# A change to a kernel

A Trainium2 kernel in Tile. Each change is traced through the code before it is run; then its result is given, and at the end why.

## The inputs

From the reference program:

~~~python
kernel_name = 'mk_conv_seq_d4_conv_nchw512_24daa1'
~~~

The reference program's inputs, by name, type and shape:

~~~text
x: float32 [2, 512, 32, 32]
L0_conv_bn1_g: float32 [512]
L0_conv_bn1_b: float32 [512]
L0_conv_bn2_g: float32 [512]
L0_conv_bn2_b: float32 [512]
L0_conv_qw: float32 [8, 64, 64]
L0_conv_kw: float32 [8, 64, 64]
L0_conv_vw: float32 [8, 64, 64]
L0_conv_out_w: float32 [512, 512]
L0_conv_out_b: float32 [512]
L0_conv_off_dw_w: float32 [64, 1, 6, 6]
L0_conv_off_dw_b: float32 [64]
L0_conv_off_pw_w: float32 [2, 64]
L0_conv_cpb_w1: float32 [2, 128]
L0_conv_cpb_b1: float32 [128]
L0_conv_cpb_w2: float32 [128, 128]
L0_conv_cpb_b2: float32 [128]
L0_conv_cpb_w3: float32 [128, 1]
L0_conv_cpb_b3: float32 [1]
L0_conv_mlp_w1: float32 [2048, 512]
L0_conv_mlp_b1: float32 [2048]
L0_conv_mlp_w2: float32 [512, 2048]
L0_conv_mlp_b2: float32 [512]
L1_conv_dw_w: float32 [256, 1, 3, 3]
L1_conv_dw_b: float32 [256]
L1_conv_pw_w: float32 [512, 256, 1, 1]
L1_conv_pw_b: float32 [512]
L1_conv_off_w: float32 [18, 512, 3, 3]
L1_conv_off_b: float32 [18]
L1_conv_dc_w: float32 [512, 512, 3, 3]
L1_conv_dc_b: float32 [512]
L1_conv_ln_g: float32 [512]
L1_conv_ln_b: float32 [512]
L1_conv_a_dw_w: float32 [256, 1, 3, 3]
L1_conv_a_dw_b: float32 [256]
L1_conv_a_pw_w: float32 [512, 256, 1, 1]
L1_conv_a_pw_b: float32 [512]
L2_conv_wq: float32 [64, 512]
L2_conv_bq: float32 [64]
L2_conv_wk: float32 [64, 512]
L2_conv_bk: float32 [64]
L2_conv_wv: float32 [512, 512]
L2_conv_bv: float32 [512]
L2_conv_gamma: float32 [1]
L3_conv_gn_scale: float32 [512]
L3_conv_gn_bias: float32 [512]
L3_conv_W_qkv: float32 [512, 1536]
L3_conv_b_qkv: float32 [1536]
L3_conv_W_out: float32 [512, 512]
L3_conv_b_out: float32 [512]
~~~

## The kernel

This version passes the check below. Parts that the changes do not touch are left out, as marked.

~~~python
import math
from contextlib import ExitStack
import numpy as np
import concourse.bass as bass
import concourse.tile as tile
from concourse import mybir
F32 = mybir.dt.float32
AF = mybir.ActivationFunctionType
ALU = mybir.AluOpType
AX = mybir.AxisListType
PSUM = bass.MemoryType.PSUM
B = 2
C = 512
CC = 4
HW = 1024
NP = 8
# ... lines 17 to 32 left out
    at, n = {}, 0
    for name, a in parts:
        at[name] = (n, a.shape[1])
# ... lines 36 to 43 left out
def constants():
    p = np.arange(128)
    px, py = (p % 32).astype(np.float32), (p // 32).astype(np.float32)
# ... lines 47 to 51 left out
    line = (2.0 * np.arange(32, dtype=np.float32) / np.float32(31) - 1.0).astype(np.float32)
    groups = np.zeros((128, 128), np.float32)
# ... lines 54 to 56 left out
    taps = np.zeros((HW, 9, 2), np.float32)
# ... lines 58 to 60 left out
    taps = taps.reshape(8, 128, 18).transpose(1, 0, 2).reshape(128, 144)
    parts = [
# ... lines 63 to 72 left out
    packed, at = _pack(parts)
    return packed, at, taps
def layouts(i):
    f = np.float32
    z = np.zeros
    parts = []
# ... lines 79 to 86 left out
        parts.append((name, np.concatenate([_twice(halves[0]), _twice(halves[1])], axis=1)))
# ... lines 88 to 105 left out
    cst, cst_at, taps = constants()
# ... lines 107 to 121 left out
    dc_w = np.asarray(i["L1_conv_dc_w"]).reshape(C, CC, 128, 9).transpose(2, 3, 1, 0)
    qkv = np.asarray(i["L3_conv_W_qkv"]).reshape(C, 8, 3, 64)
    arrays = {
        "x": np.asarray(i["x"]).reshape(B, C, HW),
        "vec": vec,
        "cst": cst,
        "taps": taps,
# ... lines 129 to 137 left out
        "pw_w": _rows(np.asarray(i["L1_conv_pw_w"]).reshape(C, 256).T),
        "a_pw_w": _rows(np.asarray(i["L1_conv_a_pw_w"]).reshape(C, 256).T),
# ... lines 140 to 145 left out
        "bv_row": np.asarray(i["L2_conv_bv"]).reshape(1, C),
        "w_qkv": np.stack([_rows(qkv[:, :, s].reshape(C, C)) for s in range(3)], axis=1),
        "b_v_row": b_qkv[:, 2].reshape(1, C),
        "w_out": _rows(i["L3_conv_W_out"]),
    }
    return {k: np.ascontiguousarray(v) for k, v in arrays.items()}, vec_at, cst_at
class Net:
# ... lines 153 to 158 stand in the diff
        self.cst_t = self.load("cst", self.keep, self.nc.gpsimd)
    def load_x(self):
        for b in range(B):
            for cc in range(CC):
                queue = (self.nc.sync, self.nc.gpsimd)[cc % 2]
                rows = slice(128 * cc, 128 * cc + 128)
                queue.dma_start(out=self.x[:, b, cc, :], in_=self.ins["x"][b, rows, :])
    def load(self, name, pool, queue=None):
        src = self.ins[name]
        t = pool.tile(list(src.shape), F32, name=name + "_t", tag=name)
        (queue or self.nc.sync).dma_start(out=t, in_=src)
        return t
    def load_row(self, name, pool):
        src = self.ins[name]
        t = pool.tile([128, src.shape[1]], F32, name=name + "_t", tag=name)
        self.nc.gpsimd.dma_start(out=t, in_=src.partition_broadcast(128))
        return t
    def vec(self, name, i=0, rows=slice(None)):
        at = self.vec_at[name][0] + i
        return self.vec_t[rows, at : at + 1]
    def vecs(self, name):
        at, n = self.vec_at[name]
        return self.vec_t[:, at : at + n]
    def cst(self, name, rows=slice(None)):
        at, n = self.cst_at[name]
# ... lines 184 to 191 stand in the diff
    for i, _ in enumerate(main):
        if i >= first and (i - first) % every == 0:
            next(aside, None)
    for _ in aside:
        pass
def layers0and1(net):
    nc = net.nc
    bn = 1.0 / math.sqrt(1.0 + 1e-5)
    s2 = net.keep.tile([128, CC], F32, name="s2", tag="s2")
    nc.vector.tensor_scalar(s2, net.vecs("bn2_g"), bn, None, ALU.mult)
    with ExitStack() as later:
        scores = ExitStack()
        sim_pool = net.pool(scores, "l0_sim", side="right")
        simT = sim_pool.tile([128, NP, HW], F32, name="simT", tag="simT")
        vbd = sim_pool.tile([128, NP, 128], F32, name="vbd", tag="vbd")
        with ExitStack() as l0a:
# ... lines 208 to 212 left out
            dram = net.pool(l0a, "cpb_dram", space=bass.MemoryType.DRAM)
# ... lines 214 to 216 left out
            parts = queries_keys_values(net, bn, simT, q_flat, q_pad, kbd, vbd, feat, first)
            nc.sync.dma_start(out=w2, in_=net.ins["w2"])
            biased_scores(net, q_pad, kbd, feat, w2, simT, first, parts)
        later.enter_context(net.tc.manual_schedule(engines={mybir.EngineType.PE}))
        with ExitStack() as l0b:
            mlp = Mlp(net, l0b, s2)
            out_w = net.load("out_w", net.pool(scores, "out_w", side="right"))
            soft = net.pool(scores, "att_tmp", 2, side="right")
            with ExitStack() as ctx:
                ps = net.psum(ctx, "att_ps", 4)
                for _ in softmax_values(net, 0, simT, vbd, soft, ps):
                    pass
            mlp.open_psum(l0b)
            with ExitStack() as ctx:
                ps = net.psum(ctx, "att_ps1", 1)
                project(net, 0, simT, out_w, mlp.bank)
                weave(mlp.run(0), softmax_values(net, 1, simT, vbd, soft, ps), 1, 3)
                project(net, 1, simT, out_w, mlp.bank)
# ... lines 235 to 248 stand in the diff
    for i in (2 * p, 2 * p + 1):
        parts[i, kh] = []
        for a in range(2):
            t = pool.tile([128, 32, 32], F32, name="ab", tag=f"ab{a}")
            flat = t.rearrange("p j i -> p (j i)")
            r = 16 * a + i
            nc.sync.dma_start(
                out=flat, in_=feat[r : r + 1, HW * kh : HW * kh + HW].partition_broadcast(128)
            )
            bias = net.vec("cpb_b1") if a == 0 else 0.0
            nc.scalar.activation(flat, flat, AF.Identity, bias=bias, scale=net.vec("cpb_w1", a))
            parts[i, kh].append(t)
    return parts
ON_TENSOR = 11
def queries_keys_values(net, bn, simT, q_flat, q_pad, kbd, vbd, feat, first):
    nc, x = net.nc, net.x
    ident = net.cst("ident")
    xnT = simT.rearrange("p (b q) (h c) -> p b (q h) c", b=B, c=C)
    with ExitStack() as ctx:
        w = net.pool(ctx, "qkv_w")
        ps = net.psum(ctx, "qkv_ps", 8)
# ... lines 270 to 279 left out
        def bank(name):
            return ps.tile([128, 512], F32, name=name, tag="ps")
        with ExitStack() as part:
            tmp = net.pool(part, "qkv_x", 2)
# ... lines 284 to 288 left out
            for p in range(NP):
# ... lines 290 to 303 left out
                for q in range(2):
                    pt = bank("pt")
# ... lines 306 to 314 left out
            pd = bank("pd")
            acc = tmp.tile([128, NP, 72], F32, name="off_acc", tag="off_acc", bufs=1)
            rows = acc.rearrange("p n (y x) -> p (n y) x", x=8)
# ... lines 318 to 341 left out
        with ExitStack() as part:
# ... lines 343 to 355 left out
            for r in range(4):
                rows = slice(32 * r, 32 * r + 32)
# ... lines 358 to 366 left out
            parts = tmp.tile([128, 2, 16, 32], F32, name="signed", tag="signed")
# ... lines 368 to 387 left out
            rows = feat[:, :]
# ... lines 389 to 399 left out
            def away(h, a, neg_at):
                t = tmp.tile([128, 512], F32, name="away", tag="away", bufs=4)
                nc.scalar.activation(t, grids[2 * h + a][0], AF.Abs, bias=neg_at, scale=32.0 / 7.0)
                return t
            def near(t, out):
# ... lines 405 to 416 left out
            for c in range(8):
                wts = []
# ... lines 419 to 422 left out
                    wt = tmp.tile([128, 512], F32, name="wts", tag="wts", bufs=4)
# ... lines 424 to 476 left out
def biased_scores(net, q_pad, kbd, feat, w2, simT, first, parts):
    nc = net.nc
    with ExitStack() as ctx:
        small = net.pool(ctx, "cpb_w", 1)
# ... lines 481 to 515 left out
        def second_layer(pair):
# ... lines 517 to 530 left out
            lo = lows.tile([128, HW], F32, name="lo", tag="lo")
            nc.scalar.activation(lo, phs[0], AF.Relu, bias=b2_lo)
            hi = highs.tile([128, HW], F32, name="hi", tag="hi")
# ... lines 534 to 559 left out
        groups = [(p, j) for p in range(NP) for j in range(0, 64, 2)]
        pending = None
        sim = None
        for p, j in groups:
# ... lines 564 to 567 left out
            sums = []
# ... lines 569 to 583 left out
def softmax_values(net, b, simT, vbd, tmp, ps):
    nc = net.nc
    ident = net.cst("ident")
    def banks(name):
        return ps.tile([128, HW], F32, name=name, tag="two")
    def attention(p):
        pt = banks("pt").rearrange("p (h j) -> p h j", j=64)
# ... lines 591 to 614 left out
        at = tmp.tile([128, HW], F32, name="at", tag="at")
        nc.scalar.copy(at, pb)
        return at
    def product(p, at):
        po = banks("po")
        for n in range(2):
            nc.tensor.matmul(
                po[:, half(n)], lhsT=vbd[:, p, :], rhs=at[:, half(n)], start=True, stop=True
            )
        nc.vector.tensor_copy(simT[:, p, :], po)
    first = CC * b
    ahead = attention(first)
    yield
    for p in range(first, first + CC):
        now = ahead
        if p + 1 < first + CC:
            ahead = attention(p + 1)
            yield
        at = values(p, now)
        yield
        product(p, at)
        yield
def project(net, b, simT, out_w, bank):
    nc, x = net.nc, net.x
    for oc in range(CC):
        for n in range(2):
            po = bank("po")
            for k in range(CC):
                nc.tensor.matmul(
                    po,
                    lhsT=out_w[:, k, 128 * oc : 128 * oc + 128],
                    rhs=simT[:, CC * b + k, half(n)],
# ... lines 647 to 649 left out
            xt = x[:, b, oc, half(n)]
            nc.vector.scalar_tensor_tensor(xt, po, net.vec("out_b", oc), xt, ALU.add, ALU.add)
class Mlp:
    LAG = 2
# ... lines 654 to 661 stand in the diff
        self.ps = self.net.psum(ctx, "mlp_ps", 2)
    def bank(self, name):
        return self.ps.tile([128, 512], F32, name=name, tag="ps")
    def run(self, b):
        net, nc, x = self.net, self.net.nc, self.net.x
        for n in range(2):
            xn = self.xp.tile([128, CC, 512], F32, name="xn2", tag="xn2")
            for cc in range(CC):
                nc.vector.tensor_scalar(
                    xn[:, cc, :],
                    x[:, b, cc, half(n)],
                    self.s2[:, cc : cc + 1],
                    net.vec("bn2_b", cc),
                    ALU.mult,
                    ALU.add,
                )
            accs = [
# ... lines 679 to 681 left out
            def add(m):
                for oc in range(CC):
                    nc.tensor.matmul(
                        accs[oc],
# ... lines 686 to 690 left out
            for m in range(16):
# ... lines 692 to 700 left out
                h = self.hp.tile([128, 512], F32, name="h", tag="h")
                nc.scalar.activation(h, ph, AF.Gelu, bias=net.vec("mlp_b1", m))
                hs.append(h)
                if m >= self.LAG:
                    add(m - self.LAG)
                yield
            for m in range(16 - self.LAG, 16):
                add(m)
            for oc in range(CC):
                xt = x[:, b, oc, half(n)]
                nc.vector.scalar_tensor_tensor(
                    xt, accs[oc], net.vec("mlp_b2", oc), xt, ALU.add, ALU.add
                )
SHIFTS = (35, 36, 69, 70)
FIRSTS = 34 * 30 + 31
# ... lines 716 to 725 stand in the diff
        )
# ... lines 727 to 739 stand in the diff
        self.corners[b] = corners
        dw = tmp.tile([128, 2, 32, 32], F32, name="dw", tag="dw")
        for cc in range(2):
            nc.scalar.copy(
# ... lines 744 to 746 left out
            for t in range(9):
                ky, kx = divmod(t, 3)
                view = self.x_pad[:, ky : ky + 32, kx : kx + 32]
                if t == 0:
                    nc.vector.tensor_scalar(
                        acc, view, net.vec("dw", 9 * cc), net.vec("dw_b", cc), ALU.mult, ALU.add
                    )
                else:
# ... lines 755 to 760 stand in the diff
        flat = dw.rearrange("p c y x -> p c (y x)")
# ... lines 762 to 768 stand in the diff
                        lhsT=self.pw_w[:, k, 128 * oc : 128 * oc + 128],
                        rhs=flat[:, k, half(n)],
                        start=(k == 0),
                        stop=(k == 1),
                    )
                d = d_pad[:, oc, 1 + 16 * n : 17 + 16 * n, 1:33]
                nc.scalar.activation(
                    d,
                    pd.rearrange("p (y x) -> p y x", x=32),
# ... lines 778 to 780 left out
                nc.vector.bn_stats(stats[:, n, :], d)
                yield
            mv = tmp.tile([128, 2], F32, name="mv", tag="mv", bufs=2)
            nc.vector.bn_aggr(mv, stats)
            rstd = tmp.tile([128, 1], F32, name="rstd", tag="rstd", bufs=2)
            nc.vector.tensor_scalar(rstd, mv[:, 1:2], 1e-5, None, ALU.add)
            nc.scalar.activation(rstd, rstd, AF.Sqrt)
            nc.vector.reciprocal(rstd, rstd)
# ... lines 789 to 812 stand in the diff
                    nc.tensor.matmul(
                        po[32 * n : 32 * n + 18, :].rearrange("p (y x) -> p y x", x=32),
                        lhsT=self.off_w[:, cc, t, :],
                        rhs=d_pad[:, cc, 16 * n + ky : 16 * n + ky + 16, kx : kx + 32],
                        start=(t == 0 and cc == 0),
# ... lines 818 to 824 stand in the diff
            rows = slice(32 * n, 32 * n + 18)
            nc.vector.tensor_scalar(
                pos[:, n, :], po[rows, :], net.vec("off_b", rows=rows), None, ALU.add
            )
        yield
        self.samples(b, pos, bank)
    def channel_gate(self, b, bank):
        net, nc, x, tmp = self.net, self.net.nc, self.net.x, self.tmp
        gate = self.small.tile([128, CC], F32, name="gate", tag="gate")
        self.gate[b] = gate
        pooled = tmp.tile([128, 2, 2], F32, name="pooled", tag="pooled")
        for cc in range(2):
# ... lines 837 to 839 left out
            nc.vector.tensor_scalar(
                pooled[:, cc, 1:2], pooled[:, cc, 1:2], 1.0 / HW, None, ALU.mult
            )
            nc.vector.tensor_scalar(
# ... lines 844 to 847 left out
                ALU.mult,
# ... lines 849 to 851 left out
        for oc in range(CC):
# ... lines 853 to 861 left out
        nc.vector.tensor_tensor(
            gs,
            pg[:, : 2 * CC].rearrange("p (c t) -> p c t", t=2),
            net.vecs("a_pw_b").unsqueeze(2).to_broadcast([128, CC, 2]),
# ... lines 866 to 869 left out
    def samples(self, b, pos, bank):
        net, nc, tmp = self.net, self.net.nc, self.tmp
        ident = net.cst("ident")
        idx = self.small.tile([128, 8, 9], mybir.dt.int32, name="idx", tag="idx")
        wts = self.small.tile([128, 8, 9, 4], F32, name="wts", tag="wts")
        self.idx[b], self.wts[b] = idx, wts
        pp = bank("pp")
        for c in range(8):
            n, at = divmod(128 * c, 512)
            nc.tensor.transpose(
# ... lines 880 to 887 stand in the diff
        )
        inside, first, above = new("inside"), new("first"), new("above")
        whole = new("whole", mybir.dt.int32)
        nc.vector.tensor_scalar(inside, at, 0.0, 30.0, ALU.max, ALU.min)
        nc.vector.tensor_copy(whole, inside)
        nc.vector.tensor_copy(first, whole)
        nc.vector.tensor_tensor(above, first, inside, ALU.is_gt)
        nc.vector.tensor_tensor(first, first, above, ALU.subtract)
        row = tmp.tile([128, 8, 9], F32, name="row", tag="row")
        nc.vector.scalar_tensor_tensor(
# ... lines 898 to 908 stand in the diff
        for k in range(4):
            dy, dx = divmod(k, 2)
            nc.vector.tensor_tensor(
# ... lines 912 to 923 stand in the diff
        self.ps_acc = net.psum(ctx, "df_acc", 1)
        self.ps_t = net.psum(ctx, "df_t", 2)
        self.ps_s = net.psum(ctx, "df_s", 1)
        self.kept = {}
        for k in range(self.KEPT):
# ... lines 929 to 973 stand in the diff
                    self.ps_acc.tile([128, 512], F32, name="acc", tag=f"acc{oc}")
# ... lines 975 to 981 stand in the diff
                        accs[oc],
                        lhsT=w[:, cc, 128 * oc : 128 * oc + 128],
                        rhs=now[:, cc, :],
                        start=(k == 0 and cc == 0),
# ... lines 986 to 1000 stand in the diff
        dc = self.tmp.tile([128, CC, 512], F32, name="dc", tag="dc")
# ... lines 1002 to 1008 stand in the diff
            )
# ... lines 1010 to 1019 stand in the diff
            )
            yield
        rstd = self.tmp.tile([128, 512], F32, name="rstd", tag="rstd")
# ... lines 1023 to 1028 stand in the diff
            nc.scalar.activation(
                t, t, AF.Sigmoid, bias=net.vec("ln_b", oc), scale=net.vec("ln_g", oc)
            )
            nc.vector.tensor_tensor(
                t.rearrange("p (y x) -> p y x", x=32),
                t.rearrange("p (y x) -> p y x", x=32),
                d_pad[:, oc, 1 + 16 * n : 17 + 16 * n, 1:33],
                ALU.mult,
# ... lines 1037 to 1042 stand in the diff
    nc.vector.tensor_scalar(out, z, 0.0, 10.0, ALU.max, ALU.mult)
    nc.vector.tensor_tensor(out, out, e, ALU.add)
class Linear:
    def __init__(self, net, ctx, **kw):
        self.net, nc = net, net.nc
        w = net.pool(ctx, "l2_w", **kw)
        self.tmp = net.pool(ctx, "l2_tmp", 1, **kw)
        self.wk, self.wv, self.wq = (net.load(n, w) for n in ("wk", "wv", "wq"))
        self.bk, self.bv = net.load_row("bk_row", w), net.load_row("bv_row", w)
        self.ones = w.tile([128, 64], F32, name="ones2", tag="ones2")
        nc.gpsimd.memset(self.ones, 1.0)
    def run(self, b, bank, kv_bank):
        net, nc, x, tmp = self.net, self.net.nc, self.net.x, self.tmp
        pk = bank("pk")
        for t in range(8):
# ... lines 1058 to 1065 left out
            if t % 2 == 1:
                yield
# ... lines 1068 to 1105 left out
        nc.scalar.copy(kv, pkv[:64, :])
        ksum = tmp.tile([64, 64], F32, name="ksum", tag="ksum")
        nc.vector.tensor_scalar(ksum, pks[:64, :64], 1e-10, None, ALU.add)
        yield
        for n in range(2):
            pq = bank("pq2")
            for cc in range(CC):
                nc.tensor.matmul(
                    pq[:64, :],
                    lhsT=self.wq[:, cc, :],
                    rhs=x[:, b, cc, half(n)],
# ... lines 1117 to 1121 left out
            nc.vector.tensor_scalar(
                qf, pq[:64, :], net.vec("bq", rows=slice(0, 64)), None, ALU.add
            )
            delu(nc, qf, eq, qf)
            yield
            pn = bank("pn")
            nc.tensor.matmul(pn[:64, :], lhsT=ksum, rhs=qf, start=True, stop=True)
            norm = tmp.tile([64, 512], F32, name="norm", tag="norm")
            nc.vector.reciprocal(norm, pn[:64, :])
            nc.vector.scalar_tensor_tensor(
                qf, norm, net.vec("gamma", rows=slice(0, 64)), qf, ALU.mult, ALU.mult
            )
            yield
            for oc in range(CC):
                pa = bank("pa")
                nc.tensor.matmul(
                    pa, lhsT=kv[:, 128 * oc : 128 * oc + 128], rhs=qf, start=True, stop=True
                )
# ... lines 1140 to 1145 stand in the diff
        nc = net.nc
        w = net.pool(ctx, "l3_w")
        self.act = net.pool(ctx, "l3_act", 1)
        self.small = net.pool(ctx, "l3_small", 2)
        self.w_q, self.w_k, self.w_v = (
# ... lines 1151 to 1157 stand in the diff
        nc.vector.tensor_scalar(self.b_q, net.vecs("b_q"), 64**-0.5, None, ALU.mult)
        self.h, self.v, self.qk = {}, {}, {}
# ... lines 1160 to 1196 stand in the diff
                x[:, b, cc, :],
                mul[:, cc : cc + 1],
                add[:, cc : cc + 1],
# ... lines 1200 to 1206 stand in the diff
        self.v[b] = v
        for t in range(8):
            pv = bank("pv3")
            for k in range(CC):
                nc.tensor.matmul(
                    pv,
                    lhsT=h[:, k, 128 * t : 128 * t + 128],
                    rhs=self.w_v[:, k, :],
# ... lines 1215 to 1217 left out
                if k < CC - 1:
                    yield
            nc.vector.tensor_tensor(v[:, t, :], pv, self.b_v, ALU.add)
            yield
    def queries_keys(self, b, hp, bank):
        net, nc, h = self.net, self.net.nc, self.h[b]
        for s in range(2):
            out = self.act.tile([128, HW], F32, name="qk", tag=f"qk{s}", bufs=(B * CC, CC)[s])
            self.qk[b, hp, s] = out
            for n in range(2):
                pq = bank("pq3")
                for k in range(CC):
                    nc.tensor.matmul(
                        pq,
                        lhsT=(self.w_q, self.w_k)[s][:, k, 128 * hp : 128 * hp + 128],
                        rhs=h[:, k, half(n)],
# ... lines 1234 to 1236 left out
                    if k < CC - 1:
                        yield
                if s == 0:
                    nc.scalar.activation(
# ... lines 1241 to 1244 left out
                        scale=64**-0.5,
# ... lines 1246 to 1252 left out
        net, nc, x = self.net, self.net.nc, self.net.x
        for oc in range(CC):
# ... lines 1255 to 1272 left out
        net = self.net
        self.tmp = net.pool(ctx, "l3_tmp", 2)
        self.ps_l = net.psum(ctx, "l3_logits", 2)
        self.ps_t = net.psum(ctx, "l3_turn", 2)
        self.ps_o = net.psum(ctx, "l3_out", 1)
    def heads(self, work, fill):
        net, nc = self.net, self.net.nc
        ident = net.cst("ident")
# ... lines 1281 to 1303 left out
        def weigh(b, hp, s0, aTs):
            po = self.ps_o.tile([128, 256], F32, name="po3", tag="po3")
# ... lines 1306 to 1323 left out
        ahead = probabilities(*work[0])
        for at, (b, hp, s0) in enumerate(work):
            now = ahead
            if at + 1 < len(work):
                ahead = probabilities(*work[at + 1])
            if at % 2 == 0:
                aTs = [
                    self.tmp.tile([128, 8, 256], F32, name="aT", tag="aT", bufs=4)
                    for _ in range(2)
                ]
            for g in range(4):
                e, aT = now[g // 2], aTs[g // 2]
                pt = self.ps_t.tile([128, 512], F32, name="pt3", tag="pt3")
                for c in range(4):
                    k = 4 * (g % 2) + c
                    nc.tensor.transpose(
                        pt[:, 128 * c : 128 * c + 128], e[:, 128 * k : 128 * k + 128], ident
# ... lines 1341 to 1343 left out
                src = pt.rearrange("p (c s) -> p c s", s=128)
                if g == 0:
                    nc.vector.tensor_copy(dst, src)
                else:
                    nc.scalar.copy(dst, src)
                next(weighing, None)
                if fill:
                    steps, other, count = fill[0]
                    done += 1
                    for _ in range(done * count // (4 * steps) - (done - 1) * count // (4 * steps)):
                        next(other, None)
                    if done == 4 * steps:
                        for _ in other:
                            pass
                        fill.pop(0)
                        done = 0
            if at % 2 == 1:
                for _ in weighing:
                    pass
# ... lines 1363 to 1371 stand in the diff
        att = Attention(net, ctx)
        with ExitStack() as l2:
            linear = Linear(net, l2)
            ps = net.psum(l2, "l2_ps", 3)
            ps_kv = net.psum(l2, "l2_kv", 1)
            ps_x = net.psum(l2, "l3_ps", 3)
            def bank(name):
                return ps.tile([128, 512], F32, name=name, tag="ps")
            def kv_bank(name):
# ... lines 1381 to 1392 stand in the diff
            return ps_f.tile([128, 512], F32, name=name, tag="fill")
        first = [(0, hp, s0) for hp in range(CC) for s0 in range(0, HW, 128)]
        second = [
            (1, hp, 512 * n + s0) for n in range(2) for hp in range(CC) for s0 in range(0, 512, 128)
        ]
        def nothing():
            yield
        def output(n):
            if n == 0:
# ... lines 1402 to 1408 stand in the diff
            (4, att.queries_keys(1, 3, spare), 16),
            (8, chain(*(output(n) for n in range(2))), 32),
            (2, nothing(), 1),
            (14, att.project(1, 0, out, spare), 16),
        ]
        att.heads(first + second, fill)
        for _ in att.project(1, 1, out, spare):
            pass
def program(tc, ins, out, vec_at, cst_at):
    with ExitStack() as ctx:
        net = Net(ctx, tc, ins, vec_at, cst_at)
        layers0and1(net)
        layers2and3(net, out)
def kernel(**inputs):
    import concourse.bacc as _bacc
    from concourse.bass_utils import run_bass_kernel_spmd as _run
    arrays, vec_at, cst_at = layouts(inputs)
    nc = _bacc.Bacc("TRN2", target_bir_lowering=False, num_devices=1)
    ins = {
        k: nc.dram_tensor(f"in_{k}_dram", a.shape, mybir.dt.from_np(a.dtype), kind="ExternalInput").ap()
        for k, a in arrays.items()
    }
    out = nc.dram_tensor("out_dram", (B, C, HW), F32, kind="ExternalOutput").ap()
# ... lines 1432 to 1434 left out
    return r.results[0]["out_dram"].reshape(B, C, 32, 32)
~~~

## The check

Each version is built for the chip and then run in the instruction-level simulator with its race detector on. The run must end, and the outputs must be finite and agree with the reference within bounds. A version can fail by a data race, a semaphore race, a deadlock, NaN or inf, wrong values, a read of memory that it has not written, or a refusal by the build. The simulator fills memory that was never written with NaN and refuses most reads of bytes that still belong to an earlier tile. Tile gives a tile its slot at its first write; tiles of one tag take their slots in the order in which the code first writes them, while other ready work may be reordered; a deadlock over slots is found when the kernel is built.

## Change 1, to the kernel above

~~~diff
--- before.py
+++ after.py
@@ -153,6 +153,7 @@
     def __init__(self, ctx, tc, ins, vec_at, cst_at):
         self.tc, self.nc, self.ins = tc, tc.nc, ins
         self.vec_at, self.cst_at = vec_at, cst_at
+        self.terms = {}
         self.keep = ctx.enter_context(tc.tile_pool(name="keep", bufs=1))
         self.x = self.keep.tile([128, B, CC, HW], F32, name="x_all", tag="x_all")
         self.vec_t = self.load("vec", self.keep)
@@ -184,8 +185,14 @@
         return self.cst_t[rows, at : at + n]
     def pool(self, ctx, name, bufs=1, **kw):
         return ctx.enter_context(self.tc.tile_pool(name=name, bufs=bufs, **kw))
+    def bank(self, ctx, name):
+        ps = self.psum(ctx, name)
+        return lambda tile: ps.tile([128, 512], F32, name=tile, tag=name)
     def psum(self, ctx, name, bufs=1, **kw):
         return ctx.enter_context(self.tc.tile_pool(name=name, bufs=bufs, space=PSUM, **kw))
+def chain(*parts):
+    for part in parts:
+        yield from part
 def half(n):
     return slice(512 * n, 512 * n + 512)
 def weave(main, aside, first=0, every=1):
@@ -235,14 +242,30 @@
             scores.close()
             features = Features(net, later)
             with ExitStack() as ctx:
-                ps = net.psum(ctx, "ft_ps0", 2)
-                weave(mlp.run(1), features.run(0, ps), 4, 1)
+                bank, turn = (net.bank(ctx, n) for n in ("ft_ps0", "ft_ps1"))
+                weave(mlp.run(1), features.run(0, bank, turn, False), 4, 1)
         with ExitStack() as l1:
             deform = Deform(net, l1, features)
+            convolution = deform.run()
+            def image():
+                for _ in range(72):
+                    yield next(convolution)
             with ExitStack() as ctx:
-                ps = net.psum(ctx, "ft_ps1", 1)
-                weave(deform.run(0), features.run(1, ps), 10, 2)
-            for _ in deform.run(1):
+                bank = net.bank(ctx, "ft_ps2")
+                weave(image(), features.run(1, bank, deform.spare, True), 2, 1)
+            features.own.close()
+            linear = Linear(net, l1, side="right")
+            kv_bank = net.bank(l1, "l2_kv")
+            aside = chain(
+                linear.run(0, deform.spare, kv_bank),
+                group_norm_terms(net, linear.tmp, 0, deform.spare),
+            )
+            for i, _ in enumerate(image()):
+                if i >= 14 and i % 2 == 0:
+                    next(aside, None)
+            for _ in deform.tail:
+                next(aside, None)
+            for _ in aside:
                 pass
 def first_layer(net, pool, feat, p, kh):
     nc, parts = net.nc, {}
@@ -654,8 +677,8 @@
     def __init__(self, net, ctx, s2):
         self.net, self.s2 = net, s2
         w = net.pool(ctx, "mlp_w")
-        self.xp = net.pool(ctx, "mlp_x", 2)
-        self.hp = net.pool(ctx, "mlp_h", self.LAG + 3)
+        self.xp = net.pool(ctx, "mlp_x", 1)
+        self.hp = net.pool(ctx, "mlp_h", self.LAG + 2)
         self.w1, self.w2 = net.load("mlp_w1", w), net.load("mlp_w2", w)
     def open_psum(self, ctx):
         self.acc = self.net.psum(ctx, "mlp_acc", 1)
@@ -716,10 +739,14 @@
 class Features:
     def __init__(self, net, ctx):
         self.net, nc = net, net.nc
-        w = net.pool(ctx, "ft_w", side="right")
-        self.tmp = net.pool(ctx, "ft_tmp", side="right")
         self.small = net.pool(ctx, "ft_small", B, side="right")
-        self.ctx = ctx
+        self.ones = self.small.tile([128, 128], F32, name="ones", tag="ones", bufs=1)
+        nc.gpsimd.memset(self.ones, 1.0 / C)
+        self.got = net.pool(ctx, "df_got", 4, side="right")
+        self.pads = [net.pool(ctx, "ft_pad0", side="right")]
+        self.own = ExitStack()
+        w = net.pool(self.own, "ft_w", side="right")
+        self.tmp = net.pool(self.own, "ft_tmp", side="right")
         self.dram = net.pool(ctx, "l1_dram", B, space=bass.MemoryType.DRAM)
         self.pw_w, self.a_pw_w, self.off_w, self.taps = (
             net.load(n, w) for n in ("pw_w", "a_pw_w", "off_w", "taps")
@@ -727,13 +754,10 @@
         self.x_pad = w.tile([128, 34, 34], F32, name="x_pad", tag="x_pad")
         nc.gpsimd.memset(self.x_pad, 0.0)
         self.d_pad, self.corners, self.gate, self.idx, self.wts = {}, {}, {}, {}, {}
-    def run(self, b, ps):
+    def run(self, b, bank, turn, spread):
         net, nc, x, tmp = self.net, self.net.nc, self.net.x, self.tmp
         ident = net.cst("ident")
-        def bank(name):
-            return ps.tile([128, 512], F32, name=name, tag="ps")
-        pads = net.pool(self.ctx, f"ft_pad{b}", side="right")
-        d_pad = pads.tile([128, CC, 34, 34], F32, name="d_pad", tag="d_pad")
+        d_pad = self.pads[b].tile([128, CC, 34, 34], F32, name="d_pad", tag="d_pad")
         nc.gpsimd.memset(d_pad, 0.0)
         self.d_pad[b] = d_pad
         corners = self.dram.tile([FIRSTS, 4 * C], F32, name="corners", tag="corners")
@@ -755,6 +779,8 @@
                     nc.vector.scalar_tensor_tensor(
                         acc, view, net.vec("dw", 9 * cc + t), acc, ALU.mult, ALU.add
                     )
+                if spread:
+                    yield
         yield
         self.channel_gate(b, bank)
         yield
@@ -762,7 +788,7 @@
         for oc in range(CC):
             stats = tmp.tile([128, 2, nc.vector.BN_STATS_DIM], F32, name="stats", tag="stats", bufs=2)
             for n in range(2):
-                pd = bank("pd")
+                pd = (bank, turn)[n]("pd")
                 for k in range(2):
                     nc.tensor.matmul(
                         pd,
@@ -789,24 +815,23 @@
             d = d_pad[:, oc, 1:33, 1:33]
             nc.vector.tensor_scalar(d, d, mv[:, 0:1], rstd, ALU.subtract, ALU.mult)
         yield
-        rows = corners.rearrange("r (s c) -> r s c", c=C)
+        table = corners.rearrange("r (s c) -> r s c", c=C)
         flat = d_pad.rearrange("p c y x -> p c (y x)")
-        for c in range(9):
-            pt = bank("pt")
+        po = bank("po")
+        for t in range(9):
+            pt = turn("pt")
             for oc in range(CC):
                 nc.tensor.transpose(
-                    pt[:, 128 * oc : 128 * oc + 128], flat[:, oc, 128 * c : 128 * c + 128], ident
+                    pt[:, 128 * oc : 128 * oc + 128], flat[:, oc, 128 * t : 128 * t + 128], ident
                 )
             dT = tmp.tile([128, C], F32, name="dT", tag="dT", bufs=3)
             nc.scalar.copy(dT, pt)
             for s, shift in enumerate(SHIFTS):
-                lo, hi = max(0, shift - 128 * c), min(128, FIRSTS + shift - 128 * c)
-                at = 128 * c - shift
-                nc.sync.dma_start(out=rows[at + lo : at + hi, s, :], in_=dT[lo:hi, :])
-            if c % 2 == 1:
+                lo, hi = max(0, shift - 128 * t), min(128, FIRSTS + shift - 128 * t)
+                at = 128 * t - shift
+                nc.sync.dma_start(out=table[at + lo : at + hi, s, :], in_=dT[lo:hi, :])
+            if spread:
                 yield
-        po = bank("po")
-        for t in range(9):
             ky, kx = divmod(t, 3)
             for cc in range(CC):
                 for n in range(2):
@@ -818,7 +843,8 @@
                         stop=(t == 8 and cc == CC - 1),
                         skip_group_check=True,
                     )
-            if t < 8:
+            yield
+            if spread:
                 yield
         pos = tmp.tile([18, 2, 512], F32, name="pos18", tag="pos18")
         for n in range(2):
@@ -880,8 +906,8 @@
                 pp[:, 18 * c : 18 * c + 18], pos[:, n, at : at + 128], ident[:18, :18]
             )
         shape = [128, 8, 9, 2]
-        def new(name, dtype=F32):
-            return tmp.tile(shape, dtype, name=name, tag=name)
+        def new(name, dtype=F32, tag=None):
+            return tmp.tile(shape, dtype, name=name, tag=tag or name)
         at = new("at")
         nc.vector.tensor_tensor(
             at.rearrange("p c k a -> p (c k a)"), pp[:, :144], self.taps, ALU.add
@@ -898,11 +924,11 @@
             row, first[:, :, :, 0], 34.0, first[:, :, :, 1], ALU.mult, ALU.add
         )
         nc.vector.tensor_copy(idx, row)
-        away = new("away")
+        away = new("away", tag="inside")
         nc.vector.tensor_tensor(away, at, first, ALU.subtract)
         near = []
         for k in range(2):
-            t = new(f"near{k}")
+            t = new(f"near{k}", tag=("above", "near")[k])
             nc.scalar.activation(t, away, AF.Abs, bias=net.cst("minus")[:, k : k + 1])
             nc.scalar.activation(t, t, AF.Relu, bias=1.0, scale=-1.0)
             near.append(t)
@@ -912,12 +938,14 @@
                 wts[:, :, :, k], near[dy][:, :, :, 0], near[dx][:, :, :, 1], ALU.mult
             )
 class Deform:
-    KEPT = 2
+    KEPT = 1
     def __init__(self, net, ctx, features):
         self.net, self.f = net, features
         nc = net.nc
+        features.pads.append(net.pool(ctx, "ft_pad1"))
         w = net.pool(ctx, "df_w")
-        self.got = net.pool(ctx, "df_got", 4)
+        self.got = [features.got, net.pool(ctx, "df_more", 1)]
+        self.sums = net.pool(ctx, "df_sum", 2)
         self.sp = net.pool(ctx, "df_smp", 2)
         self.tmp = net.pool(ctx, "df_tmp", 1)
         self.wt = net.pool(ctx, "df_wt", 2)
@@ -929,45 +957,50 @@
             t = w.tile([128, CC, C], F32, name="dc_w_t", tag=f"dc_w{k}")
             nc.sync.dma_start(out=t, in_=net.ins["dc_w"][:, k, :, :])
             self.kept[k] = t
-        self.ones = w.tile([128, 128], F32, name="ones", tag="ones")
-        nc.gpsimd.memset(self.ones, 1.0 / C)
+        self.ones = features.ones
+        self.gathered = 0
     def weights(self, k):
         if k in self.kept:
             return self.kept[k]
         t = self.wt.tile([128, CC, C], F32, name="dc_w_t", tag="dc_w")
         self.net.nc.sync.dma_start(out=t, in_=self.net.ins["dc_w"][:, k, :, :])
         return t
-    def run(self, b):
-        net, nc, x = self.net, self.net.nc, self.net.x
-        ident = net.cst("ident")
+    def spare(self, name):
+        return self.ps_s.tile([128, 512], F32, name=name, tag="psm")
+    def sample(self, b, n, k, q, out):
+        nc, ident = self.net.nc, self.net.cst("ident")
         corners, idx, wts = self.f.corners[b], self.f.idx[b], self.f.wts[b]
-        def sample(n, k, q, out):
-            c = 4 * n + q
-            g = self.got.tile([128, 4, C], F32, name="got", tag="got")
-            nc.gpsimd.indirect_dma_start(
-                out=g.rearrange("p s c -> p (s c)"),
-                out_offset=None,
-                in_=corners[:, :],
-                in_offset=bass.IndirectOffsetOnAxis(ap=idx[:, c, k : k + 1], axis=0),
-            )
-            t = g[:, 0, :]
-            nc.scalar.activation(t, t, AF.Copy, scale=wts[:, c, k, 0:1])
-            for s in range(1, 4):
-                nc.vector.scalar_tensor_tensor(
-                    t, g[:, s, :], wts[:, c, k, s : s + 1], t, ALU.mult, ALU.add
-                )
-            pt = self.ps_t.tile([128, CC, 128], F32, name="pt", tag="pt")
-            for cc in range(CC):
-                nc.tensor.transpose(pt[:, cc, :], t[:, 128 * cc : 128 * cc + 128], ident)
-            nc.scalar.copy(out[:, :, 128 * q : 128 * q + 128], pt)
+        c = 4 * n + q
+        pool = self.got[self.gathered % 5 == 4]
+        self.gathered += 1
+        g = pool.tile([128, 4, C], F32, name="got", tag="got")
+        nc.gpsimd.indirect_dma_start(
+            out=g.rearrange("p s c -> p (s c)"),
+            out_offset=None,
+            in_=corners[:, :],
+            in_offset=bass.IndirectOffsetOnAxis(ap=idx[:, c, k : k + 1], axis=0),
+        )
+        t = g[:, 0, :]
+        nc.scalar.activation(t, t, AF.Copy, scale=wts[:, c, k, 0:1])
+        whole = self.sums.tile([128, C], F32, name="sum", tag="sum")
+        for s in range(1, 4):
+            nc.vector.scalar_tensor_tensor(
+                whole if s == 3 else t, g[:, s, :], wts[:, c, k, s : s + 1], t, ALU.mult, ALU.add
+            )
+        pt = self.ps_t.tile([128, CC, 128], F32, name="pt", tag="pt")
+        for cc in range(CC):
+            nc.tensor.transpose(pt[:, cc, :], whole[:, 128 * cc : 128 * cc + 128], ident)
+        nc.scalar.copy(out[:, :, 128 * q : 128 * q + 128], pt)
+    def run(self):
+        nc = self.net.nc
         def new():
             return self.sp.tile([128, CC, 512], F32, name="smp", tag="smp")
-        taps = [(n, k) for n in range(2) for k in range(9)]
+        taps = [(b, n, k) for b in range(B) for n in range(2) for k in range(9)]
         ahead, w_ahead = new(), self.weights(0)
         for q in range(4):
-            sample(0, 0, q, ahead)
-        norm = None
-        for at, (n, k) in enumerate(taps):
+            self.sample(*taps[0], q, ahead)
+        self.tail = iter(())
+        for at, (b, n, k) in enumerate(taps):
             now, w = ahead, w_ahead
             if k == 0:
                 accs = [
@@ -975,7 +1008,7 @@
                     for oc in range(CC)
                 ]
             if at + 1 < len(taps):
-                ahead, w_ahead = new(), self.weights(taps[at + 1][1])
+                ahead, w_ahead = new(), self.weights(taps[at + 1][2])
             for cc in range(CC):
                 for oc in range(CC):
                     nc.tensor.matmul(
@@ -986,15 +1019,12 @@
                         stop=(k == 8 and cc == CC - 1),
                     )
                 if at + 1 < len(taps):
-                    sample(*taps[at + 1], cc, ahead)
-                if norm is not None:
-                    next(norm, None)
+                    self.sample(*taps[at + 1], cc, ahead)
+                next(self.tail, None)
                 yield
             if k == 8:
-                norm = self.normalize(b, n, accs)
-                next(norm)
-        for _ in norm:
-            pass
+                self.tail = self.normalize(b, n, accs)
+                next(self.tail)
     def normalize(self, b, n, accs):
         net, nc, x = self.net, self.net.nc, self.net.x
         d_pad, gate = self.f.d_pad[b], self.f.gate[b]
@@ -1002,7 +1032,7 @@
         for oc in range(CC):
             nc.scalar.activation(dc[:, oc, :], accs[oc], AF.Identity, bias=net.vec("dc_b", oc))
         yield
-        mean = self.ps_s.tile([128, 512], F32, name="mean", tag="psm")
+        mean = self.spare("mean")
         for oc in range(CC):
             nc.tensor.matmul(
                 mean, lhsT=self.ones, rhs=dc[:, oc, :], start=(oc == 0), stop=(oc == CC - 1)
@@ -1010,10 +1040,11 @@
         yield
         for oc in range(CC):
             nc.vector.tensor_tensor(dc[:, oc, :], dc[:, oc, :], mean, ALU.subtract)
-        yield
-        var = self.ps_s.tile([128, 512], F32, name="var", tag="psm")
+            if oc % 2 == 1:
+                yield
+        var = self.spare("var")
         for oc in range(CC):
-            sq = self.tmp.tile([128, 512], F32, name="sq", tag="sq", bufs=2)
+            sq = self.tmp.tile([128, 512], F32, name="sq", tag="sq", bufs=1)
             nc.scalar.activation(sq, dc[:, oc, :], AF.Square)
             nc.tensor.matmul(
                 var, lhsT=self.ones, rhs=sq, start=(oc == 0), stop=(oc == CC - 1)
@@ -1023,6 +1054,7 @@
         nc.vector.tensor_scalar(rstd, var, 1e-5, None, ALU.add)
         nc.scalar.activation(rstd, rstd, AF.Sqrt)
         nc.vector.reciprocal(rstd, rstd)
+        yield
         for oc in range(CC):
             t = dc[:, oc, :]
             nc.vector.tensor_tensor(t, t, rstd, ALU.mult)
@@ -1037,6 +1069,7 @@
             )
             xt = x[:, b, oc, half(n)]
             nc.vector.scalar_tensor_tensor(xt, t, gate[:, oc : oc + 1], xt, ALU.add, ALU.mult)
+            yield
 def delu(nc, out, e, z):
     nc.vector.tensor_scalar(e, z, 0.0, None, ALU.min)
     nc.scalar.activation(e, e, AF.Exp, scale=10.0)
@@ -1140,6 +1173,39 @@
                 xt = x[:, b, oc, half(n)]
                 nc.vector.tensor_tensor(xt, xt, pa, ALU.add)
                 yield
+def group_norm_terms(net, pool, b, bank):
+    nc, x = net.nc, net.x
+    def small(name):
+        return pool.tile([128, CC], F32, name=name, tag=name)
+    st = pool.tile([128, CC, 2], F32, name="st", tag="st")
+    for cc in range(CC):
+        stats = pool.tile([128, 2, nc.vector.BN_STATS_DIM], F32, name="stats3", tag="stats3")
+        for n in range(2):
+            nc.vector.bn_stats(stats[:, n, :], x[:, b, cc, half(n)])
+        nc.vector.bn_aggr(st[:, cc, :], stats)
+        yield
+    mean, gmean, spread = small("mean"), small("gmean"), small("spread")
+    nc.vector.tensor_copy(mean, st[:, :, 0])
+    pm = bank("pm")
+    nc.tensor.matmul(pm[:, :CC], lhsT=net.cst("groups"), rhs=mean, start=True, stop=True)
+    nc.vector.tensor_copy(gmean, pm[:, :CC])
+    nc.vector.tensor_tensor(spread, mean, gmean, ALU.subtract)
+    nc.vector.tensor_tensor(spread, spread, spread, ALU.mult)
+    nc.vector.tensor_tensor(spread, spread, st[:, :, 1], ALU.add)
+    yield
+    pvar = bank("pvar")
+    nc.tensor.matmul(pvar[:, :CC], lhsT=net.cst("groups"), rhs=spread, start=True, stop=True)
+    mul, add = (
+        net.keep.tile([128, CC], F32, name=n, tag=f"gn_{n}{b}") for n in ("mul", "add")
+    )
+    nc.vector.tensor_scalar(mul, pvar[:, :CC], 1e-6, None, ALU.add)
+    nc.scalar.activation(mul, mul, AF.Sqrt)
+    nc.vector.reciprocal(mul, mul)
+    nc.vector.tensor_tensor(mul, mul, net.vecs("gn_scale"), ALU.mult)
+    nc.vector.tensor_tensor(add, gmean, mul, ALU.mult)
+    nc.vector.tensor_tensor(add, net.vecs("gn_bias"), add, ALU.subtract)
+    net.terms[b] = mul, add
+    yield
 class Attention:
     def __init__(self, net, ctx):
         self.net = net
@@ -1151,7 +1217,7 @@
             w.tile([128, CC, C], F32, name="w_qkv_t", tag=f"w_qkv{s}") for s in range(3)
         )
         self.w_pool = w
-        for s, t in enumerate((self.w_q, self.w_k, self.w_v)):
+        for s, t in ((2, self.w_v), (0, self.w_q), (1, self.w_k)):
             nc.sync.dma_start(out=t, in_=net.ins["w_qkv"][:, s, :, :])
         self.b_v = net.load_row("b_v_row", w)
         self.b_q = w.tile([128, CC], F32, name="b_q8", tag="b_q8")
@@ -1160,37 +1226,11 @@
     def load_out(self):
         self.w_out = self.w_pool.tile([128, CC, C], F32, name="w_out_t", tag="w_qkv2")
         self.net.nc.sync.dma_start(out=self.w_out, in_=self.net.ins["w_out"])
-    def normalize(self, b, bank):
-        net, nc, x, tmp = self.net, self.net.nc, self.net.x, self.small
-        def small(name):
-            return tmp.tile([128, CC], F32, name=name, tag=name)
-        st = tmp.tile([128, CC, 2], F32, name="st", tag="st")
-        for cc in range(CC):
-            stats = tmp.tile([128, 2, nc.vector.BN_STATS_DIM], F32, name="stats3", tag="stats3")
-            for n in range(2):
-                nc.vector.bn_stats(stats[:, n, :], x[:, b, cc, half(n)])
-            nc.vector.bn_aggr(st[:, cc, :], stats)
-        mean, gmean, spread = small("mean"), small("gmean"), small("spread")
-        nc.vector.tensor_copy(mean, st[:, :, 0])
-        yield
-        pm = bank("pm")
-        nc.tensor.matmul(pm[:, :CC], lhsT=net.cst("groups"), rhs=mean, start=True, stop=True)
-        nc.vector.tensor_copy(gmean, pm[:, :CC])
-        nc.vector.tensor_tensor(spread, mean, gmean, ALU.subtract)
-        nc.vector.tensor_tensor(spread, spread, spread, ALU.mult)
-        nc.vector.tensor_tensor(spread, spread, st[:, :, 1], ALU.add)
-        yield
-        pvar = bank("pvar")
-        nc.tensor.matmul(pvar[:, :CC], lhsT=net.cst("groups"), rhs=spread, start=True, stop=True)
-        mul, add = small("mul"), small("add")
-        nc.vector.tensor_scalar(mul, pvar[:, :CC], 1e-6, None, ALU.add)
-        nc.scalar.activation(mul, mul, AF.Sqrt)
-        nc.vector.reciprocal(mul, mul)
-        nc.vector.tensor_tensor(mul, mul, net.vecs("gn_scale"), ALU.mult)
-        nc.vector.tensor_tensor(add, gmean, mul, ALU.mult)
-        nc.vector.tensor_tensor(add, net.vecs("gn_bias"), add, ALU.subtract)
+    def normalize(self, b):
+        nc, x = self.net.nc, self.net.x
         h = self.act.tile([128, CC, HW], F32, name="h", tag="h")
         self.h[b] = h
+        mul, add = self.net.terms[b]
         for cc in range(CC):
             nc.vector.tensor_scalar(
                 h[:, cc, :],
@@ -1200,7 +1240,7 @@
                 ALU.mult,
                 ALU.add,
             )
-        yield
+            yield
     def values(self, b, bank):
         net, nc, h = self.net, self.net.nc, self.h[b]
         v = self.act.tile([128, 8, C], F32, name="v3", tag="v3", bufs=2)
@@ -1363,9 +1403,6 @@
                 weighing = weigh(b, hp, s0 - 128, aTs)
         for _ in weighing:
             pass
-def chain(*parts):
-    for part in parts:
-        yield from part
 def layers2and3(net, out):
     with ExitStack() as ctx:
         ctx.enter_context(net.tc.manual_schedule(engines={mybir.EngineType.PE}))
@@ -1381,12 +1418,11 @@
                 return ps_kv.tile([128, 512], F32, name=name, tag="kv")
             def wide(name):
                 return ps_x.tile([128, 512], F32, name=name, tag="psx")
-            for _ in linear.run(0, bank, kv_bank):
-                pass
-            for _ in att.normalize(0, wide):
-                pass
+            second = linear.run(1, bank, kv_bank)
+            for _ in att.normalize(0):
+                next(second)
             main = chain(att.values(0, wide), *(att.queries_keys(0, hp, wide) for hp in range(CC)))
-            weave(main, linear.run(1, bank, kv_bank), 3, 3)
+            weave(main, second, 3, 3)
         att.open_heads(ctx)
         ps_f = net.psum(ctx, "l3_fill", 1)
         def spare(name):
@@ -1402,7 +1438,7 @@
                 att.load_out()
             return att.project(0, n, out, spare)
         fill = [
-            (4, att.normalize(1, spare), 3),
+            (4, chain(group_norm_terms(net, att.small, 1, spare), att.normalize(1)), 10),
             (14, att.values(1, spare), 32),
             (14, chain(*(att.queries_keys(1, hp, spare) for hp in range(2))), 32),
             (4, att.queries_keys(1, 2, spare), 16),
~~~

### Trace

1. The hunks in order.
 - `Net.__init__`: `self.terms`. `Net.bank`: a one-buffer PSUM pool with one tag. `chain` moves up.
 - `layers0and1`: two feature banks for image 0. One `convolution` generator is taken 72 items at a time by `image()`. `features.run(1, bank, deform.spare, True)` is woven in. Then `features.own.close()`, a right-side `Linear`, `kv_bank` and the aside chain.
 - `Mlp`: `xp` goes from 2 buffers to 1, `hp` from 5 to 4.
 - `Features`: pools reordered, `ones` moved in. `run` takes `bank, turn, spread`; `pd` alternates banks; `pt` goes to `turn`; transposes and offset matmuls share one loop with extra yields.
 - `samples`: tags `inside`, `above` and `near` shared.
 - `Deform`: KEPT 1, a `df_more` gather buffer, a `sum` tile, `spare` on tag `psm`, one `run` over 36 taps, `self.tail`.
 - `normalize`: `spare` tiles, more yields, `sq` at 1 buffer.
 - `group_norm_terms` is split from `Attention.normalize`; weight load order; `layers2and3` weaving and fill counts.

2. Mlp buffers. `LAG` is 2 and `add(m - 2)` follows the write of h[m], so h[m-2], h[m-1] and h[m] are live and h[m-3] has been consumed. Four buffers cover that. `xn` with one buffer: half n=1 rewrites it after the last `ph` of n=0. The writer is VectorE and needs only earlier TensorE matmuls. Both close.

3. `samples` tags. `away` takes the slot of `inside`, last read by the `above` comparison. `near0` takes the slot of `above`, last read by the subtract into `first`. Those reads come earlier in the code, and shapes and dtype match. `near1` alone has tag `near`, so both near tiles are live in different slots for the products. This closes.

4. PSUM count in the first woven part: `df_acc` 4 tags, `df_t` 2, `df_s` 1 and `ft_ps2` 1 make 8 banks. The Trainium skill gives 8 banks per partition, so it fits exactly. `ps_s` stays at `net.psum(ctx, "df_s", 1)`: tag `psm` has one slot, now used by `mean`, `var` and every `turn` tile of the features of image 1.

5. Can the single `psm` slot be asked for while a tile in it is still unfinished? The code positions of `normalize` come first. Item i of `image()` is tap i // 4, cc = i % 4. Tap 8 (b=0, n=0, k=8) is items 32 to 35. On the resume for item 36, `self.tail = self.normalize(b, n, accs)` and `next(self.tail)` run the `dc` copies (yield 1). Then tap 9, cc=0 runs `next(self.tail, None)`, giving the four `mean` matmuls (yield 2). Item 37 subtracts oc 0 and 1, item 38 oc 2 and 3. The `yield` after the `var` matmul is at the indent of the loop body, so there are four: item 39 issues `var` oc 0, item 40 oc 1, item 41 oc 2, item 42 oc 3. `nc.vector.tensor_scalar(rstd, var, 1e-5, ...)` reads it at item 43. `var` thus occupies the slot from item 39 to item 43, and its TensorE writes span four items.

6. The positions of `features.run(1, bank, deform.spare, True)`. `weave(image(), ..., 2, 1)` makes one step after every item from i=2, so step s follows item s + 1. The depthwise loop yields 2 × 9 = 18 times with `spread`. Yield 19 precedes `channel_gate` (a plain call) and yield 20 follows it. The pointwise loop yields 8 times, 21 to 28. The yield before `table` is 29. Each t then has three yields: after the transposes and copies, after the offset matmuls, and again under `spread`. The transposes into `turn("pt")` of tap t run in step 30 + 3t: t=0 in step 30 (item 31), t=2 in step 36 (item 37), t=3 in step 39 (item 40), t=8 in step 54 (item 55).

7. The TensorE order around items 37 and 40. At item 37, `pt` of t=2 follows `mean`. Its slot frees once VectorE has finished the four subtracts, two of which are written at item 38. Those need only `dc` and `mean`, no later matmul, so this one closes. At item 40 the code order on TensorE is: `var` oc 1, then later deform work, then the four transposes into `pt` of t=3, then at item 41 `var` oc 2, and at item 42 `var` oc 3.

8. Does something let these transposes go ahead? `pt` is a new tile of `psm`, first written after `var`, so it gets the slot only when `var` is released. `var` is released after its last accessor, the `rstd` read, which needs `var` oc 2 and oc 3. Those stand behind the transposes. `net.tc.manual_schedule(engines={mybir.EngineType.PE})` was entered on `later`, which still encloses this loop, so TensorE is kept in written order and the matmuls are not moved ahead. The wait is a cycle: `pt` on release of `var`, release on `var` oc 3, `var` oc 3 on `pt` in the TensorE order. Neither `df_t` nor `ft_ps2` can serve, since `turn` is bound to `spare`.

9. Could a miscount by one item save it? Transposes recur every third step from item 31 to item 55. The vulnerable gaps are after items 39, 40 and 41, three in a row, and any three consecutive steps in that stretch contain one `pt`. A shift of one or two items changes only which t is caught.

10. The second pass has its own fault. `image()` draws exactly 72 items; the first ends after item 71, with the rest of tap 17 done on the next resume. The second ends at the last `yield` of tap 35. Nothing resumes `convolution` after that, so `self.tail = self.normalize(1, 1, accs)` never runs. `for _ in deform.tail` then iterates the exhausted tail of (1, 0), which was advanced past its 13 yields during items 36 to 48. `x[:, 1, :, 512:]` would miss its update, a wrong value if the kernel ever ran.

11. The linear aside begins at i=14. The tail of (0, 1) reaches yield 13 at item 11, so `x[:, 0]` is complete in code order by then. Linear's inner bank use is partly left out. `group_norm_terms` has 4 + 1 + 1 = 6 yields and `normalize` 4, which matches the count 10.

12. Forecast. The slot cycle at tap t=3 of image 1's features holds on every schedule that keeps TensorE in written order, and the build meets it first. The missing last normalization would show only as wrong values afterwards. A deadlock over slots is expected.

Verdict before the run: it deadlocks (chance of passing: 3 in 100).

### Result

The version deadlocked.

~~~text
DeadlockException: Deadlock detected!
Tile dc_w_t_15428 (needed by I-15429, InstDMACopy from kernel.py::966) is waiting for a slot of tag 'dc_w' of pool 'df_wt' (bufs=2); all of that tag's slots are held by dc_w_t_15195, dc_w_t_15306.
Tile got_15605 (needed by I-15608, InstDMACopy from kernel.py::977) is waiting for a slot of tag 'got' (without tag= or offset=, a tile's tag is its name) of pool 'df_more' (bufs=1); all of that tag's slots are held by got_15465.
Tile sum_15402 (needed by I-15405, InstTensorScalarPtr from kernel.py::987) is waiting for a slot of tag 'sum' (without tag= or offset=, a tile's tag is its name) of pool 'df_sum' (bufs=2); all of that tag's slots are held by sum_15350, sum_15380.
Tile pt_15330 (needed by I-15331, InstMatmult from kernel.py::824) is waiting for a slot of tag 'psm' of pool 'df_s' (bufs=1); all of that tag's slots are held by var_15301.
Tile sq_15390 (needed by I-15391, InstActivation from kernel.py::1048) is waiting for a slot of tag 'sq' (without tag= or offset=, a tile's tag is its name) of pool 'df_tmp' (bufs=1); all of that tag's slots are held by sq_15360.
Tile got_15556 (needed by I-15559, InstDMACopy from kernel.py::977) is waiting for a slot of tag 'got' (without tag= or offset=, a tile's tag is its name) of pool 'df_got' (bufs=4); all of that tag's slots are held by got_15397, got_15434, got_15488, got_15522.
If the tiles on a line above must be live at the same time, raise bufs= for their tag or give some of them another tag.
  line 1468, in kernel: with tile.TileContext(nc) as tc:
~~~

## Trying a fix

Step 8 found it: pt_15330 waits for the one psm slot held by var_15301, its TensorE writes split by yields. Repair: write var in one step, move one bank from df_t to df_s for linear's likely overlaps, and resume convolution for step 10's missing tail.

~~~diff
--- before.py
+++ after.py
@@ -264,4 +264,6 @@
                 if i >= 14 and i % 2 == 0:
                     next(aside, None)
+            for _ in convolution:
+                pass
             for _ in deform.tail:
                 next(aside, None)
@@ -951,6 +953,6 @@
         self.wt = net.pool(ctx, "df_wt", 2)
         self.ps_acc = net.psum(ctx, "df_acc", 1)
-        self.ps_t = net.psum(ctx, "df_t", 2)
-        self.ps_s = net.psum(ctx, "df_s", 1)
+        self.ps_t = net.psum(ctx, "df_t", 1)
+        self.ps_s = net.psum(ctx, "df_s", 2)
         self.kept = {}
         for k in range(self.KEPT):
@@ -1050,5 +1052,5 @@
                 var, lhsT=self.ones, rhs=sq, start=(oc == 0), stop=(oc == CC - 1)
             )
-            yield
+        yield
         rstd = self.tmp.tile([128, 512], F32, name="rstd", tag="rstd")
         nc.vector.tensor_scalar(rstd, var, 1e-5, None, ALU.add)
~~~

The four var matmuls now stand together in TensorE order, so no transposes wait between them. PSUM stays at 4 + 1 + 2 + 1 = 8 banks. With one df_t bank each transpose group waits only for a ScalarE copy of an earlier one. Resuming convolution starts the last normalization before its tail is drained. The main risk is a left-out part of linear.run that keeps more than two banks live at once. Chance of passing: 77 in 100.

The patched version passed the check.

The pass confirms the `psm` cycle is gone; neither the bank move nor the resumed `convolution` was tested alone, and the patched version was not run on a chip. The fault is cured with more order than needed: by the count of the printed lines, two `psm` slots or an unsplit `var` would each close the reported cycle, though neither was run without the other. Given up are `var`'s spread and a `df_t` slot. `linear.run`'s overlaps were guessed, and whether it would need the second `psm` slot rests on left-out lines. "waits only for a ScalarE copy" is false: transposes also read `whole`, which VectorE writes.

## Why change 1 failed

The deciding rule comes from the code and the build's message: under `manual_schedule(engines={mybir.EngineType.PE})` TensorE keeps written order, so a transpose that waits for a slot also holds back every matmul written after it. Before the change, image 1's features drew from their own pool `ft_ps1`, and `psm` served only `mean` and `var`.

The second fault has its own rule: a generator runs the code after a `yield` only when it is resumed, so the last normalization needs one more draw on `convolution`.

On a chip. The build stops while the instructions are being ordered, so no program exists and nothing reaches a chip.

The trace in hindsight. Steps 5, 6 and 8 decided it, and their counts hold: `var` open over items 39 to 42, `pt` of t=3 after item 40, TensorE in written order.

Step 7 is false where it says "`var` oc 1, then later deform work, then the four transposes": `next(self.tail, None)` is followed at once by `yield`, so item 40's deform matmuls and sample transposes come before `var` oc 1, and the feature transposes directly after it. The cycle is unchanged. Step 1 also lists tag `near` as shared, but only `near1` has it, as step 3 says.

Step 10's second fault is real in the code, but the deadlock hid it, and no run showed its wrong values. The patched version exhausts `convolution` before it drains `deform.tail`. Steps 2 and 11 rest partly on left-out lines. The result settles the doubt in step 9 about a shifted count.

To carry over. When a generator that keeps a PSUM accumulator open across yields is woven with another that draws from the same tag, count the tag's slots against the tiles open at each yield, with TensorE held in written order. When a generator is cut into fixed counts of items, check that the code after its last yield still runs.
